# Transformer layer with relative-position attention and a top-two gated mixture of experts

A Trainium2 kernel in raw Bass, and a series of changes to it. Each change is traced through the code, then its result is given.

Each engine runs its own program: a prologue, mostly for batch 0, then `body(t)` over trips of four units with eight head steps each, so that projection, attention, gating and the experts of different batches overlap. The tensor engine writes PSUM banks such as LX, PT, RT, H0, H1 and OB, and the scalar and vector engines copy or reduce them into SBUF. LX is shared by many small products, and `lx_free()` makes each new writer wait for the copies listed in `lx[0]`. Gpsimd computes the reciprocal deviations and multiplies most expert blocks by their gate weights, while the sync queue moves tensors to and from HBM. The engines are ordered by counted semaphores, with most waits computed from the batch, unit or block number.

## The inputs

The reference program's inputs, by name, type and shape:

~~~text
L0_attn_x: float32 [32, 256, 128]
L0_attn_W_qkv: float32 [128, 384]
L0_attn_b_qkv: float32 [384]
L0_attn_W_out: float32 [128, 128]
L0_attn_b_out: float32 [128]
L0_attn_rel_emb_k: float32 [129, 8]
L0_attn_rel_emb_v: float32 [129, 8]
L0_ffn_gate_kernel: float32 [128, 8]
L0_ffn_w0_kernel: float32 [8, 128, 256]
L0_ffn_w1_kernel: float32 [8, 128, 256]
L0_ffn_wo_kernel: float32 [8, 256, 128]
~~~

## The kernel

This version passes the check below. Parts that the changes do not touch are left out, as marked.

~~~python
from contextlib import ExitStack
import numpy as np
import concourse.bass as bass
from concourse import mybir
from concourse.alu_op_type import AluOpType as ALU
F32 = mybir.dt.float32
F32R = mybir.dt.float32r
U32 = mybir.dt.uint32
ACT = mybir.ActivationFunctionType
AX = mybir.AxisListType
P = 128
NB, S, D = 32, 256, 128
H, HD = 16, 8
R = 64
NC = S // P
UH = 8
HU = 4
NU = NB * H // UH
NE, HID = 8, 256
NM = HID // P
BT = 512
NK = NB * S // BT
WIN = R + P
PITCH = WIN + P
VS = 32
EPS = 1e-5
BIG = 3.0e38
def counted(eng, reg, count):
    if isinstance(count.v, int):
        return count.v
    eng.reg_mov(reg, count.v)
    return reg
class Num:
    def __init__(self, v, i):
        self.v, self.i = v, i
    def __mul__(self, k):
        return Num(self.v * k, self.i * k)
    def __add__(self, k):
        return Num(self.v + k, self.i + k)
    def __sub__(self, k):
        return self + (-k)
def layer_program(nc, x, w_qkv, w_out, gate, w0, w1, wo, bqk, bv, bout, ek_win, ek_ref, ev_rows, ev_edge,
                  ident_in, sel_in, pick_in, iota_in, mask_in, out):
    ctx = ExitStack()
    with ctx:
        def sb(name, shape, dt=F32):
            return ctx.enter_context(nc.sbuf_tensor(name, shape, dt))
        def bank(name):
            return ctx.enter_context(nc.psum_tensor(name, [P, 512], F32))
        def sem(name):
            return ctx.enter_context(nc.semaphore(name))
# ... lines 52 to 134 left out
        lscr = nc.dram_tensor("lscr", [2, NC, P, HU, PITCH], F32, kind="Internal").ap()
        pscr = nc.dram_tensor("pscr", [2, NC, P, HU, PITCH], F32, kind="Internal").ap()
        x1d = nc.dram_tensor("x1d", [NB * S, D], F32, kind="Internal").ap()
        CST, IST = P * HU * PITCH, HU * PITCH
        def by_key(half, c):
            return bass.AP(lscr.tensor, (half * NC + c) * CST + P - 1, [[IST - 1, P], [PITCH, HU], [1, WIN]])
        def by_offset(half, c):
            return bass.AP(pscr.tensor, (half * NC + c) * CST + c, [[IST + 1, P], [PITCH, HU], [1, WIN]])
# ... lines 143 to 187 left out
        LOOP = (4, 15)
        LAST = NK + 2
# ... lines 190 to 198 left out
        def _(sp):
# ... lines 200 to 266 left out
            def body(t):
                for s in range(4):
                    u = t * 4 + s
                    for n in range(UH):
                        if n in (0, 4):
                            half = 1 if n == 0 else 0
                            pu, lu = (u - 1, u) if n == 0 else (u, u + 1)
                            if 0 <= pu.i < NU:
                                store_p(pu, half, (s + 1) % 2 if n == 0 else s % 2)
                            if 1 <= lu.i < NU:
                                store_l(lu, half)
                            if 0 <= pu.i < NU:
                                load_prel(pu, half)
                            if 1 <= lu.i < NU:
                                load_bias(lu, half)
                        if t.i == 0 and s < 2 and n == 1:
                            if s == 0:
                                sp.wait_ge(s_boot, 1)
                            else:
                                sp.wait_ge(s_part, 2)
                            sp.dma_start(stage.rearrange("p (n h) -> p n h", n=NE),
                                         (w0, w1)[s].rearrange("n e h -> e n h")).then_inc(s_stage, 16)
                        if s % 2 == 0:
                            b = t * 2 + s // 2
                            if n == 3 and b.i + 2 < NB:
                                ready = counted(sp, counts[0], b * 2 + 2)
                                sp.wait_ge(s_margin, 16 * 8)
                                sp.wait_ge(s_xn, ready)
                                sp.dma_start(xt[:, (s // 2) % 2, :, :], x_v[(b + 2).v]).then_inc(s_x[(s // 2) % 2], 16)
                            if n == 2 and 0 <= b.i - 2 < NB:
                                pb = b - 2
                                ready = counted(sp, counts[0], pb + 1)
                                sp.wait_ge(s_margin, 16 * 8)
                                sp.wait_ge(s_x1, ready)
                                sp.dma_start(x1_v[pb.v], x1[:, :, :]).then_inc(s_x1w, 16)
                        else:
                            b = t * 2 + (s - 3) // 2
                            if n == 2 and 0 <= b.i < NB:
                                if b.i >= 1:
                                    ready = counted(sp, counts[0], b * 1)
                                sp.wait_ge(s_margin, 16 * 8)
                                if b.i >= 1:
                                    sp.wait_ge(s_x1, ready)
                                sp.dma_start(xb[:, :, :], x_v[b.v]).then_inc(s_xr, 16)
                        k = t - 3
                        if s in (1, 2) and 0 <= k.i < NK:
                            if s == 1 and n == 1:
                                ready0 = counted(sp, counts[0], k * 32 + 32)
                                if k.i >= 1:
                                    ready1 = counted(sp, counts[1], k * 16)
                                sp.wait_ge(s_margin, 16 * 8)
                                sp.wait_ge(s_x1w, ready0)
                                if k.i >= 1:
                                    sp.wait_ge(s_out, ready1)
                                sp.dma_start(xo[:, :, :], x1_kv[k.v]).then_inc(s_xo, 16)
                            if s == 2 and n == 0:
                                ready = counted(sp, counts[0], k + 1)
                                sp.wait_ge(s_margin, 16 * 8)
                                sp.wait_ge(s_fin, ready)
                                sp.dma_start(out_v[k.v], xo[:, :, :]).then_inc(s_out, 16)
            iterations(sp, body)
            sp.wait_ge(s_x1w, 16 * NB)
            sp.wait_ge(s_out, 16 * NK)
        @block.gpsimd
        def _(gp_):
            counts = [gp_.alloc_register(f"gp__count{i}") for i in range(3)]
            gp_.memset(sneg[:, 0, :, :], 0.0).then_inc(s_zero, 1)
            def spread(b):
                if b.i >= 1:
                    ready0 = counted(gp_, counts[0], b * 2)
                ready1 = counted(gp_, counts[1], b * 2 + 2)
                gp_.wait_ge(s_zero, 1)
                if b.i >= 1:
                    gp_.wait_ge(s_xn, ready0)
                gp_.wait_ge(s_mv, ready1)
                gp_.tensor_scalar(vare[:, :], mv[:, :, 1], EPS, None, ALU.add).then_inc(s_ve, 1)
                gp_.wait_ge(s_ve, (b + 1).v)
                gp_.tensor_tensor(rstd[:, :], vare[:, :], mhalf[:, :], ALU.pow).then_inc(s_rs, 1)
            gp_.memset(mhalf[:, :], -0.5).then_inc(s_mh, 1)
            gp_.wait_ge(s_mh, 1)
            spread(Num(0, 0))
            spread(Num(1, 1))
            gp_.wait_ge(s_boot, 1)
            def body(t):
                for s in range(4):
                    for n in range(UH):
                        q = s * UH + n
                        if s % 2 == 0:
                            pb = t * 2 + s // 2 - 2
                            if n == 2 and 0 <= pb.i < NB:
                                if pb.i >= 1:
                                    ready0 = counted(gp_, counts[0], pb * 2)
                                ready1 = counted(gp_, counts[1], pb * 2 + 2)
                                gp_.wait_ge(s_zero, 1)
                                if pb.i >= 1:
                                    gp_.wait_ge(s_xn2, ready0)
                                gp_.wait_ge(s_mv2, ready1)
                                gp_.tensor_scalar(vare2[:, :], mv2[:, :, 1], EPS, None, ALU.add).then_inc(s_ve2, 1)
                                gp_.wait_ge(s_ve2, (pb + 1).v)
                                gp_.tensor_tensor(rstd2[:, :], vare2[:, :], mhalf[:, :], ALU.pow).then_inc(s_rs2, 1)
                        else:
                            nb = t * 2 + s // 2 + 2
                            if n == 7 and nb.i < NB:
                                spread(nb)
                            pb = t * 2 + (s - 3) // 2
                            par = ((s - 3) // 2) % 2
                            if 0 <= pb.i < NB:
                                if n == 2:
                                    gp_.wait_ge(s_tail, (pb * 8 + 8).v)
                                    if pb.i >= 1:
                                        gp_.wait_ge(s_t2, (pb * 2).v)
                                    for c in range(NC):
                                        gp_.tensor_tensor(t1[:, c, :].rearrange("p (h d) -> p h d", d=HD),
                                                          tail[:, par, c, :].unsqueeze(2).to_broadcast([P, H, HD]),
                                                          ev_tail[:, c, :].rearrange("p (h d) -> p h d", d=HD),
                                                          ALU.mult).then_inc(s_t1, 1)
                                if n in (4, 5):
                                    c = n - 4
                                    gp_.wait_ge(s_t3, (pb * 2 + c + 1).v)
                                    gp_.tensor_tensor(cn[:, c, :], t3[:, c, :], edge[:, 1 - c, :],
                                                      ALU.add).then_inc(s_cn, 1)
                                if n == 6:
                                    gp_.wait_ge(s_xr, (pb * 16 + 16).v)
                                    if pb.i == 0:
                                        gp_.wait_ge(s_const2, 16 * 4)
                                    gp_.tensor_tensor(xb[:, :, :], xb[:, :, :],
                                                      bout_sb[:, :].unsqueeze(1).to_broadcast([P, NC, D]),
                                                      ALU.add).then_inc(s_xb, 1)
                        if t.i == 0 and s < 2 and n == 4:
                            w_hi, w_lo = (w[:, s, :, :].rearrange("p n h -> p (n h)") for w in (w01_hi, w01_lo))
                            gp_.wait_ge(s_stage, 16 * (s + 1))
                            gp_.tensor_copy(w_hi, stage).then_inc(s_part, 1)
                            gp_.wait_ge(s_part, 2 * s + 1)
                            gp_.tensor_tensor(w_lo, stage, w_hi.bitcast(F32), ALU.subtract).then_inc(s_part, 1)
                        k = t - 2
                        if 0 <= k.i < NK and q % 2 == 1 and t.i < NK:
                            kp = k * (NE * NM) + q // 2
                            gp_.wait_ge(s_ag, (kp + 1).v)
                            gp_.wait_ge(s_we, (k * NE + (q // 4 + 1)).v)
                            gp_.tensor_tensor(th, th, we[:, (q // 4) % 2, :], ALU.mult).then_inc(s_agw, 1)
            iterations(gp_, body)
        @block.tensor
        def _(pe):
            mm, tr = nc.tensor.matmul, nc.tensor.transpose
            lx = [[]]
            def lx_free():
                for taken, count in lx[0]:
                    if count.i > 0:
                        pe.wait_ge(taken, count.v)
            def rows_T(b):
                lx_free()
                pe.wait_ge(s_xn, (b * 2 + 2).v)
                for c in range(NC):
                    last = tr(LX[:, P * c:P * c + P], xn[:, c, :], ident[:, :])
                last.then_inc(s_xnT_ps, 1)
                lx[0] = [(s_xnT, b + 1)]
            def project(b):
                lx_free()
                pe.wait_ge(s_xnT, (b + 1).v)
                for w in range(2):
                    last = mm(LX[:, S * w:S * w + S], wqkv_sb[:, D * w:D * w + D], xnT[:, :], start=True, stop=True)
                last.then_inc(s_qk_ps, 1)
                lx[0] = [(s_qk32, b * 2 + 2)]
            def stack(b, g):
                lx_free()
                pe.wait_ge(s_hi, (b + 1).v)
                pe.wait_ge(s_lo, (b + 1).v)
                for w in range(2):
                    mm(LX[:, S * w:S * w + S], sel[:, 4 * g + 2 * w, :], qk_hi[:, w, :], start=True, stop=False)
                    last = mm(LX[:, S * w:S * w + S], sel[:, 4 * g + 2 * w + 1, :], qk_lo[:, w, :],
                              start=False, stop=True)
                last.then_inc(s_stk_ps, 1)
                lx[0] = [(s_stk, b * 4 + g + 1)]
            def values(b):
                lx_free()
                for c in range(NC):
                    last = mm(LX[:, D * c:D * c + D], xnT[:, P * c:P * c + P], wqkv_sb[:, 2 * D:3 * D],
                              start=True, stop=True)
                last.then_inc(s_v_ps, 1)
                lx[0] = [(s_v, b + 1)]
            def rel_logits(u, par, half, n):
                g, j = 2 * half + n // 4, n % 4
                lx_free()
                if n % 4 == 0:
                    pe.wait_ge(s_stk, (u * 2 + n // 4 + 1).v)
                rows = slice(32 * j, 32 * j + 32)
                for c in range(NC):
                    last = mm(LX[:, WIN * c:WIN * c + WIN], qk[rows, par, g, 0, P * c:P * c + P], ek[rows, c, :],
                              start=True, stop=True)
                last.then_inc(s_l_ps, 1)
                lx[0] = [(s_l, u * UH + n + 1)]
# ... lines 458 to 466 left out
            def transposes(u, upar, n):
                if n < 2:
                    pe.wait_ge(s_exp, (u * 16 + 14 + 2 * n).v)
                if u.i > 0 or n > 0:
                    pe.wait_ge(s_pt, (u * UH + n).v)
                for kc in range(NC):
                    for c in range(NC):
                        last = tr(PT[:, S * kc + P * c:S * kc + P * c + P], prob[:, upar, c, n, P * kc:P * kc + P],
                                  ident[:, :])
                last.then_inc(s_pt_ps, 1)
            def band_transposes(u, n, spread):
                if u.i > 0 or n > 0:
                    pe.wait_ge(s_rt, (u * UH + n).v)
                if spread is not None and spread.i > 0:
                    pe.wait_ge(s_we, spread.v)
                if n % 4 == 0:
                    pe.wait_ge(s_pr[n // 4], (u * 32 + 32).v)
# ... lines 484 to 486 left out
            def context(u, batches, par, half, n):
                if n == 0:
                    pe.wait_ge(s_v, batches.v)
                    if u.i > 0:
                        pe.wait_ge(s_cT, (u * 1).v)
# ... lines 492 to 502 left out
            def o_of(m):
                return PV[32 * (m % 4):32 * (m % 4) + 32, S * (m // 4):S * (m // 4) + S]
            def hidden(o, i, e, m):
# ... lines 506 to 508 left out
                return mm(o[:, :], w01_lo[:, i, e, cols], xw_hi[:, :], start=False, stop=True)
            def hidden_half(k, q):
                if 0 <= k.i < NK:
                    p, e, m = q // 2, q // 4, (q // 2) % 2
                    kp = k * (NE * NM) + p
                    if q % 2 == 0:
                        if p == 0:
                            pe.wait_ge(s_xw_hi, (k + 1).v)
                            pe.wait_ge(s_xw_lo, (k + 1).v)
                            if k.i == 0:
                                pe.wait_ge(s_part, 4)
                                pe.wait_ge(s_const2, 16 * 4)
                        if kp.i > 0:
                            pe.wait_ge(s_ag, (kp * 1).v)
                        hidden(H0, 0, e, m).then_inc(s_h0, 1)
                    else:
                        if kp.i > 0:
                            pe.wait_ge(s_ug, (kp * 1).v)
                        hidden(H1, 1, e, m).then_inc(s_h1, 1)
            pe.wait_ge(s_const, 16 * 12)
            rows_T(Num(0, 0))
            project(Num(0, 0))
            pe.wait_ge(s_boot, 1)
            for g in range(4):
                stack(Num(0, 0), g)
            values(Num(0, 0))
            for n in range(UH):
                rel_logits(Num(0, 0), 0, 0, n)
            def body(t):
                lx[0] = [(s_l, t * 32 + 8 if t.i < NK else Num(NU * UH, NU * UH))]
                if 0 <= (t * 2 - 2).i < NB:
                    lx[0].append((s_cnT, t * 2 - 1))
                rt_spread = (t - 2) * NE + 1 if 0 <= (t - 2).i < NK else None
                for s in range(4):
                    u = t * 4 + s
                    half = s % 2
                    for n in range(UH):
                        q = s * UH + n
                        v = u - 1
                        batches = t * 2 + (s + 1) // 2
                        if 0 <= v.i < NU:
                            transposes(v, (s + 1) % 2, n)
                        if q == 31:
                            hidden_half(t - 2, q)
                        if u.i + 1 < NU:
                            rel_logits(u + 1, ((s + 1) // 2) % 2, (s + 1) % 2, n)
                        if u.i < NU:
                            scores(u, (s // 2) % 2, half, n)
                        if 0 <= v.i < NU:
                            band_transposes(v, n, rt_spread)
# ... lines 559 to 634 left out
                        if s == 1 and n == 7 and 0 <= kf.i < NK:
                            lx_free()
                            pe.wait_ge(s_oT, (kf + 1).v)
                            for i in range(4):
                                last = tr(LX[:, P * i:P * i + P], oT[:, P * i:P * i + P], ident[:, :])
                            last.then_inc(s_f_ps, 1)
                            lx[0] = [(s_fin, kf + 1)]
                        ko, po = (k, q // 2 - 1) if q > 0 else (k - 1, NE * NM - 1)
                        if q % 2 == 0 and 0 <= ko.i < NK:
                            pe.wait_ge(s_ug, (ko * (NE * NM) + (po + 1)).v)
                            if po == 0 and ko.i > 0:
                                pe.wait_ge(s_oT, (ko * 1).v)
                            mm(OB[:, :], wo_sb[:, po // NM, po % NM, :], ug,
                               start=(po == 0), stop=(po == NE * NM - 1)).then_inc(s_wo, 1)
                        for kk, ee in ([(k, q // 4 + 1)] if q % 4 == 1 and q < 28 else [(k + 1, 0)] if q == 31 else []):
                            if 0 <= kk.i < NK:
# ... lines 651 to 653 left out
                                if x_e.i > 0:
                                    pe.wait_ge(s_we, (x_e * 1).v)
                                if ee == 0:
                                    pe.wait_ge(s_ww, (kk + 1).v)
                                mm(RT[:, :], pick[:, ee, :], ww[:, :], start=True, stop=True).then_inc(s_wb_ps, 1)
                                rt_spread = x_e + 1
                        if 0 <= v.i < NU and n % 2 == 1:
# ... lines 661 to 663 left out
        def _(act):
            f = nc.scalar.activation
            def take_xnT(b):
                act.wait_ge(s_xnT_ps, (b + 1).v)
                if b.i >= 1:
                    act.wait_ge(s_v_ps, (b * 1).v)
                if b.i >= 3:
                    act.wait_ge(s_op_ps, (b - 2).v)
                f(xnT[:, :], LX[:, 0:S], ACT.Copy).then_inc(s_xnT, 1)
            def hi_parts(b):
                act.wait_ge(s_qk32, (b * 2 + 2).v)
                if b.i >= 1:
                    act.wait_ge(s_stk_ps, (b * 4).v)
                f(qk_hi[:, :, :], qk32[:, :, :], ACT.Copy).then_inc(s_hi, 1)
            def take_stack(b, par, g):
                act.wait_ge(s_stk_ps, (b * 4 + g + 1).v)
                f(qk[:, par, g, :, :], LX[:, :].rearrange("p (w s) -> p w s", w=2), ACT.Copy).then_inc(s_stk, 1)
            take_xnT(Num(0, 0))
            hi_parts(Num(0, 0))
# ... lines 683 to 685 left out
            def body(t):
                for s in range(4):
                    u = t * 4 + s
                    for n in range(UH):
                        q = s * UH + n
                        k = t - 2
                        if q % 2 == 1 and 0 <= k.i < NK:
                            kp = k * 16 + q // 2
                            act.wait_ge(s_h0, (kp + 1).v)
                            if kp.i > 0:
                                act.wait_ge(s_ug, (kp * 1).v)
                            f(th, H0[:, :], ACT.Tanh, scale=0.5).then_inc(s_th, 1)
                        if s % 2 == 0 and n == 4 and (t * 2 + s // 2 + 1).i < NB:
                            hi_parts(t * 2 + s // 2 + 1)
                        v = u - 1
                        if 0 <= v.i < NU:
                            hp = n % 2
                            act.wait_ge(s_pt_ps, (v * UH + n + 1).v)
                            if v.i > 0 or n > 1:
                                act.wait_ge(s_pv, (v * UH + n - 1).v)
                            f(pT[:, hp, :, :], PT[:, :].rearrange("p (c s) -> p c s", c=NC), ACT.Copy).then_inc(s_pt, 1)
                            act.wait_ge(s_rt_ps, (v * UH + n + 1).v)
                            f(rT[:, hp, :], RT[:, 0:S], ACT.Copy).then_inc(s_rt, 1)
                        kn = t - 1
                        if q == 31 and 0 <= kn.i < NK:
                            act.wait_ge(s_xs, (kn * 2 + 2).v)
                            if kn.i >= 1:
                                act.wait_ge(s_h1, (kn * 16).v)
                            f(xw_hi[:, :], xs[:, :], ACT.Copy).then_inc(s_xw_hi, 1)
                        if q == 1 and 0 <= t.i - 3 < NK:
                            act.wait_ge(s_wo, ((t - 3) * 16 + 16).v)
                            if t.i > 3:
                                act.wait_ge(s_f_ps, (t - 3).v)
                            f(oT, OB[:, :], ACT.Copy).then_inc(s_oT, 1)
                        if u.i < NU:
                            if n == 0 and u.i >= 2:
                                act.wait_ge(s_pt_ps, ((u - 1) * UH).v)
                                for half in range(2):
                                    act.wait_ge(s_pw[half], ((u - 1) * 32).v)
                            for c in range(NC):
                                act.wait_ge(s_ttr, (u * 16 + 2 * n + c + 1).v)
                                f(prob[:, s % 2, c, n, :], sneg[:, n % 2, c, :], ACT.Exp,
                                  bias=nmax[:, n % 2, c:c + 1], scale=-1.0).then_inc(s_exp, 1)
                        for kk, ee in ([(k, q // 4 + 1)] if q % 4 == 1 and q < 28 else [(k + 1, 0)] if q == 31 else []):
                            if 0 <= kk.i < NK:
                                x_e = kk * NE + ee
                                act.wait_ge(s_wb_ps, (x_e + 1).v)
                                if x_e.i >= 2:
                                    act.wait_ge(s_agw, ((x_e - 1) * NM).v)
                                f(we[:, ee % 2, :], RT[:, :], ACT.Copy).then_inc(s_we, 1)
                        if 0 <= v.i < NU and n == UH - 1:
                            act.wait_ge(s_pv, (v * UH + UH).v)
                            if s % 2 == 1 and v.i >= 2:
                                act.wait_ge(s_cx_ps, ((t * 2 + (s - 3) // 2) * 2 + 2).v)
                            g = 2 * ((s + 1) % 2)
                            f(cT[:, g:g + 2, :], PV[:, :].rearrange("p (g s) -> p g s", g=2), ACT.Copy).then_inc(s_cT, 1)
                        if s % 2 == 0:
                            b = t * 2 + s // 2 + 1
# ... lines 744 to 750 left out
                            if 0 <= pb.i < NB:
                                o = BT // 2 * ((s // 2) % 2)
                                if n == 2:
                                    act.wait_ge(s_xs_ps, (pb + 1).v)
                                    if pb.i >= 2:
                                        act.wait_ge(s_xw_hi, ((t - 2) + 1).v)
                                        act.wait_ge(s_xw_lo, ((t - 2) + 1).v)
                                    f(xs[:, o:o + S], LX[:, 0:S], ACT.Copy).then_inc(s_xs, 1)
                                if n == 6:
                                    act.wait_ge(s_gd, (pb + 1).v)
                                    f(ge[:, :], gd[:, :], ACT.Exp).then_inc(s_ge, 1)
                        else:
# ... lines 763 to 767 left out
                            if 0 <= pb.i < NB and n == 6:
                                act.wait_ge(s_cnT_ps, (pb + 1).v)
                                act.wait_ge(s_v_ps, (pb + 3).v if pb.i + 2 < NB else NB)
                                f(cnT[:, :], LX[:, 0:S], ACT.Copy).then_inc(s_cnT, 1)
                            pb = t * 2 + (s - 1) // 2 - 2
                            if 0 <= pb.i < NB and n == 5:
                                o = BT // 2 * (((s - 1) // 2) % 2)
                                act.wait_ge(s_ws_ps, (pb + 1).v)
                                if pb.i >= 2:
                                    act.wait_ge(s_ww, ((t - 2) + 1).v)
                                f(ws[:, o:o + S], LX[0:2 * NE, 0:S], ACT.Copy).then_inc(s_ws, 1)
            iterations(act, body)
        @block.vector
        def _(dve):
            counts = [dve.alloc_register(f"dve_count{i}") for i in range(3)]
            V = nc.vector
            def sums(b, loads, par):
                dve.wait_ge(s_x[par], (loads * 16).v)
                if b.i >= 1:
                    dve.wait_ge(s_mv, (b * 2).v)
                for c in range(NC):
                    V.bn_stats(stat[:, c, :], xt[:, par, c, :]).then_inc(s_st, 1)
            def aggregate(b):
                ready0 = counted(dve, counts[0], b * 2 + 2)
                if b.i >= 1:
                    ready1 = counted(dve, counts[1], b * 2)
                dve.wait_ge(s_const, 16 * 12)
                dve.wait_ge(s_st, ready0)
                if b.i >= 1:
                    dve.wait_ge(s_xn, ready1)
                for c in range(NC):
                    V.bn_aggr(mv[:, c, :], stat[:, c, :]).then_inc(s_mv, 1)
            def normalise(b, par):
                dve.wait_ge(s_rs, (b + 1).v)
                if b.i >= 1:
                    dve.wait_ge(s_xnT_ps, (b * 1).v)
                for c in range(NC):
                    V.tensor_scalar(xn[:, c, :], xt[:, par, c, :], mv[:, c, 0:1], rstd[:, c:c + 1],
                                    ALU.subtract, ALU.mult).then_inc(s_xn, 1)
            def take_qk(b):
                dve.wait_ge(s_qk_ps, (b + 1).v)
                if b.i >= 1:
                    dve.wait_ge(s_lo, (b * 1).v)
                    dve.wait_ge(s_hi, (b * 1).v)
                V.tensor_scalar(qk32[:, 0, :], LX[:, 0:S], bqk_sb[:, 0:1], float(HD) ** -0.5,
                                ALU.add, ALU.mult).then_inc(s_qk32, 1)
                V.tensor_scalar(qk32[:, 1, :], LX[:, S:2 * S], bqk_sb[:, 1:2], None, ALU.add).then_inc(s_qk32, 1)
            def lo_parts(b):
                dve.wait_ge(s_hi, (b + 1).v)
                if b.i >= 1:
                    dve.wait_ge(s_stk_ps, (b * 4).v)
                V.tensor_tensor(qk_lo[:, :, :], qk32[:, :, :], qk_hi[:, :, :].bitcast(F32),
                                ALU.subtract).then_inc(s_lo, 1)
            def take_stack(b, par, g):
                dve.wait_ge(s_stk_ps, (b * 4 + g + 1).v)
                V.tensor_copy(qk[:, par, g, :, :], LX[:, :].rearrange("p (w s) -> p w s", w=2)).then_inc(s_stk, 1)
            def take_values(b, par):
                dve.wait_ge(s_v_ps, (b + 1).v)
                if b.i >= 2:
                    dve.wait_ge(s_pv, ((b - 1) * 16).v)
                V.tensor_tensor(val[:, par, :, :, 0:HD],
                                LX[:, 0:2 * D].rearrange("p (c h d) -> p c h d", c=NC, d=HD),
                                bv_sb[:, :].rearrange("p (h d) -> p h d", d=HD).unsqueeze(1).to_broadcast([P, NC, H, HD]),
                                ALU.add).then_inc(s_v, 1)
            def take_l(u, n):
                dve.wait_ge(s_l_ps, (u * UH + n + 1).v)
                if n % 4 == 0 and u.i >= 1:
                    dve.wait_ge(s_lw[n // 4], (u * 32).v)
                V.tensor_copy(lrow[:, n // 4, :, n % 4, :],
                              LX[:, 0:2 * WIN].rearrange("p (c w) -> p c w", c=NC)).then_inc(s_l, 1)
            b0 = Num(0, 0)
            sums(b0, b0 + 1, 0)
            aggregate(b0)
            V.memset(val[:, :, :, :, :], 0.0).then_inc(s_const_dve, 1)
            V.memset(ev[:, :, :], 0.0).then_inc(s_const_dve, 1)
            normalise(b0, 0)
            V.memset(bias[:, 0, :, WIN:S], 0.0)
            V.memset(bias[:, 1, :, 0:R], 0.0).then_inc(s_const_dve, 1)
            dve.wait_ge(s_const_dve, 3)
            V.memset(val[:, :, :, :, HD:HD + 1], 1.0)
            dve.wait_ge(s_const, 16 * 12)
            V.tensor_copy(sel[:, :, :].rearrange("p g m -> p (g m)"), sel_f)
            V.tensor_copy(pick[:, :, :].rearrange("p e m -> p (e m)"), pick_f)
            for c in range(NC):
                V.tensor_scalar(ek_w[:, c, :], ek_w[:, c, :], ek_r[:, c:c + 1], None,
                                ALU.subtract).then_inc(s_const_dve, 1)
            dve.wait_ge(s_const_dve, 5)
            V.tensor_copy(ek_hi[:, :, :], ek_w[:, :, :]).then_inc(s_const_dve, 1)
            dve.wait_ge(s_const_dve, 6)
            V.tensor_tensor(ek_w[:, :, :], ek_w[:, :, :], ek_hi[:, :, :].bitcast(F32),
                            ALU.subtract).then_inc(s_const_dve, 1)
            V.tensor_scalar(ek_hi[:, :, :], ek_hi[:, :, :].bitcast(F32), mask[:, 0:1], None,
                            ALU.mult).then_inc(s_const_dve, 1)
            dve.wait_ge(s_const_dve, 8)
            V.scalar_tensor_tensor(ek[:, :, :], ek_w[:, :, :], mask[:, 1:2], ek_hi[:, :, :].bitcast(F32),
                                   ALU.mult, ALU.add)
            for c in range(NC):
                V.tensor_tensor(ev[:, c, 0:HD], ev_r[:, :], edge[:, 1 - c, 0:HD], ALU.subtract)
                V.tensor_tensor(ev_tail[:, c, :], edge[:, c, :], edge[:, 1 - c, :],
                                ALU.subtract).then_inc(s_const_dve, 1)
            V.memset(cn[:, :, :], 0.0).then_inc(s_boot, 1)
            take_qk(b0)
            lo_parts(b0)
            sums(b0 + 1, b0 + 1, 1)
            aggregate(b0 + 1)
            take_values(b0, 0)
            for n in range(UH):
                take_l(b0, n)
            def head_logits(u, n):
                ready0 = counted(dve, counts[0], u * UH + n + 1)
                if n % 4 == 0:
                    ready1 = counted(dve, counts[1], u * 32 + 32)
                if u.i > 0 or n > 1:
                    ready2 = counted(dve, counts[2], u * 16 + 2 * n - 2)
                dve.wait_ge(s_const, 16 * 12)
                dve.wait_ge(s_s, ready0)
                if n % 4 == 0:
                    dve.wait_ge(s_br[n // 4], ready1)
                if u.i > 0 or n > 1:
                    dve.wait_ge(s_exp, ready2)
                for c in range(NC):
                    V.tensor_tensor_reduce(out=sneg[:, n % 2, c, :], in0=SB_[:, S * c:S * c + S],
                                           in1=bias[:, c, n, :], scale=-1.0, scalar=BIG,
                                           op0=ALU.add, op1=ALU.min,
                                           accum_out=nmax[:, n % 2, c:c + 1]).then_inc(s_ttr, 1)
            def tails(u, slot, n, prev, at):
                hf = n // 4
                dve.wait_ge(s_pr[hf], (u * 32 + 32).v)
                bp = ((slot - 1) // 2) % 2
                h0 = UH * ((slot + 1) % 2) + HU * hf
                if prev is not None and prev.i > 0:
                    dve.wait_ge(s_t1, prev.v)
                V.tensor_reduce(tail[:, bp, at // P, h0:h0 + HU],
                                prel[:, at // P, HU * hf:HU * hf + HU, at:at + R],
                                AX.X, ALU.add).then_inc(s_tail, 1)
            def x1_stats(b):
                dve.wait_ge(s_x1, (b + 1).v)
                for c in range(NC):
                    V.bn_stats(stat2[:, c, :], x1[:, c, :]).then_inc(s_st2, 1)
# ... lines 907 to 912 left out
            def x1_normalise(b):
# ... lines 914 to 916 left out
                for c in range(NC):
                    V.tensor_scalar(xn2[:, c, :], x1[:, c, :], mv2[:, c, 0:1], rstd2[:, c:c + 1],
                                    ALU.subtract, ALU.mult).then_inc(s_xn2, 1)
            def gate_top(b):
                ready = counted(dve, counts[0], b + 1)
# ... lines 922 to 932 left out
            def gate_place_float(b):
                dve.wait_ge(s_topi, (b * 2 + 2).v)
                V.tensor_copy(topf[:, :, :], topi[:, :, :]).then_inc(s_topf, 1)
            def gate_sum(b):
                dve.wait_ge(s_ge, (b + 1).v)
                V.tensor_scalar(gs[:, :], ge[:, :], 2.0, 2.0, ALU.mult, ALU.add).then_inc(s_gs, 1)
            def gate_first(b):
                dve.wait_ge(s_gs, (b + 1).v)
                V.reciprocal(gp[:, 0, :], gs[:, :]).then_inc(s_gp1, 1)
            def gate_second(b):
                dve.wait_ge(s_gp1, (b + 1).v)
                V.tensor_tensor(gp[:, 1, :], ge[:, :], gp[:, 0, :], ALU.mult).then_inc(s_gp2, 1)
            def gate_one_hot(b):
                dve.wait_ge(s_topf, (b + 1).v)
                dve.wait_ge(s_gp2, (b + 1).v)
                for c in range(NC):
                    for i, w_ in ((0, wa), (1, wb)):
                        V.tensor_scalar(w_[:, c, :], iota[:, :], topf[:, c, i:i + 1],
                                        gp[:, i, c:c + 1], ALU.is_equal, ALU.mult).then_inc(s_oh, 1)
            def gate_weights(b):
                dve.wait_ge(s_oh, (b * 4 + 4).v)
                V.tensor_tensor(wf[:, :, :], wa[:, :, :], wb[:, :, :], ALU.add).then_inc(s_wf, 1)
# ... lines 955 to 959 left out
            def gate_lo(b):
                dve.wait_ge(s_wh, (b + 1).v)
                V.tensor_tensor(wr[:, :, NE:2 * NE], wf[:, :, :], wr[:, :, 0:NE].bitcast(F32),
                                ALU.subtract).then_inc(s_wl, 1)
            EVEN = {(1, 0): x1_stats, (1, 1): x1_aggr, (2, 0): x1_normalise, (5, 0): gate_top, (5, 1): gate_place,
                    (6, 0): gate_place_float, (7, 0): gate_sum, (7, 1): gate_first}
            ODD = {(0, 0): gate_second, (0, 1): gate_one_hot, (1, 0): gate_weights, (1, 1): gate_hi, (2, 0): gate_lo}
# ... lines 967 to 978 left out
            def context_scale(b, c):
# ... lines 980 to 982 left out
                V.tensor_tensor(t3[:, c, :].rearrange("p (h d) -> p h d", d=HD),
                                t2[:, c, :].rearrange("p (h d) -> p h d", d=HD),
                                rz[:, :].unsqueeze(2).to_broadcast([P, H, HD]), ALU.mult).then_inc(s_t3, 1)
            def body(t):
                for s in range(4):
# ... lines 988 to 994 left out
                    for n in range(UH):
                        q = s * UH + n
                        k = t - 2
                        def small(half_step):
                            stage = (EVEN if even else ODD).get((n, half_step))
                            if stage is not None and 0 <= pb.i < NB:
                                stage(pb)
                            if not even and 0 <= cb.i < NB and half_step == 0 and n in (4, 5):
                                context_scale(cb, n - 4)
                            if even and b.i < NB and (n, half_step) == (4, 1):
                                lo_parts(b)
                            if even and b.i < NB and (n, half_step) == (0, 1):
                                normalise(b, par)
                            nb = b + 1
                            if not even and nb.i < NB and (n, half_step) == (5, 1):
                                sums(nb, t + 2, (par + 1) % 2)
                            if not even and nb.i < NB and (n, half_step) == (6, 1):
                                aggregate(nb)
                            if s == 3 and (n, half_step) == (6, 0) and 0 <= (t - 1).i < NK:
                                dve.wait_ge(s_ws, (t * 2).v)
                                if (t - 1).i >= 1:
                                    dve.wait_ge(s_wb_ps, ((t - 1) * NE).v)
                                V.tensor_copy(ww[:, :], ws[:, :]).then_inc(s_ww, 1)
                            if 0 <= v.i < NU and n in (1, 5):
                                prev = (t * 2 + (s - 1) // 2) * 2 - 2 if v.i >= 4 and n == 1 and not even else None
                                tails(v, s, n, prev, P * half_step)
                        ko, po = (k, q // 2 - 1) if q > 0 else (k - 1, NE * NM - 1)
                        if q % 2 == 0 and 0 <= ko.i < NK:
                            kp = ko * 16 + po
                            dve.wait_ge(s_agw, (kp + 1).v)
                            dve.wait_ge(s_h1, (kp + 1).v)
                            if kp.i >= 1:
                                dve.wait_ge(s_wo, (kp * 1).v)
                            V.tensor_tensor(ug, th, H1[:, :], ALU.mult).then_inc(s_ug, 1)
                        if q % 2 == 1 and 0 <= k.i < NK:
                            kp = k * 16 + q // 2
                            dve.wait_ge(s_th, (kp + 1).v)
                            V.scalar_tensor_tensor(th, th, 1.0, H0[:, :], ALU.add,
                                                   ALU.mult).then_inc(s_ag, 1)
                            if t.i >= NK:
                                dve.wait_ge(s_ag, (kp + 1).v)
                                dve.wait_ge(s_we, (k * NE + (q // 4 + 1)).v)
                                V.tensor_tensor(th, th, we[:, (q // 4) % 2, :], ALU.mult).then_inc(s_agw, 1)
                        if u.i + 1 < NU:
                            take_l(u + 1, n)
                        small(0)
                        if u.i < NU:
                            head_logits(u, n)
                        small(1)
                        if even and b.i < NB:
# ... lines 1045 to 1069 left out
                        if s == 1 and n == 7 and 0 <= kf.i < NK:
                            dve.wait_ge(s_f_ps, (kf + 1).v)
                            dve.wait_ge(s_xo, (kf * 16 + 16).v)
                            V.tensor_tensor(xo[:, :, :], LX[:, :].rearrange("p (j d) -> p j d", d=D), xo[:, :, :],
# ... lines 1074 to 1080 left out
def kernel(L0_attn_x, L0_attn_W_qkv, L0_attn_b_qkv, L0_attn_W_out, L0_attn_b_out, L0_attn_rel_emb_k,
# ... lines 1082 to 1084 left out
    def c_(a):
        return np.ascontiguousarray(a)
# ... lines 1087 to 1094 left out
    ev_edge = c_(np.stack([np.broadcast_to(np.tile(rv[r], H), (P, D)) for r in (0, 2 * R)], axis=1))
# ... lines 1096 to 1117 left out
    aps = [nc.dram_tensor(n, a.shape, mybir.dt.from_np(a.dtype), kind="ExternalInput").ap() for n, a in arrays.items()]
    out = nc.dram_tensor("out", (NB * S, D), F32, kind="ExternalOutput").ap()
# ... lines 1120 to 1123 left out
~~~

## The check

Each version is built for the chip and then run in the instruction-level simulator with its race detector on. The run must end, and the outputs must be finite and agree with the reference within bounds. A version can fail by a data race (a PSUM bank conflict among them), a semaphore race, a deadlock, NaN or inf, wrong values, a read of memory that it has not written, or a refusal by the build. The simulator fills memory that was never written with NaN and refuses most reads of bytes that still belong to an earlier tile.

## Change 1, to the kernel above

~~~diff
--- before.py
+++ after.py
@@ -529,11 +529,13 @@
             rows_T(Num(0, 0))
             project(Num(0, 0))
             pe.wait_ge(s_boot, 1)
-            for g in range(4):
-                stack(Num(0, 0), g)
+            for half in range(2):
+                stack(Num(0, 0), half)
+                for n in range(HU * half, HU * half + HU):
+                    rel_logits(Num(0, 0), 0, 0, n)
+            stack(Num(0, 0), 2)
+            stack(Num(0, 0), 3)
             values(Num(0, 0))
-            for n in range(UH):
-                rel_logits(Num(0, 0), 0, 0, n)
             def body(t):
                 lx[0] = [(s_l, t * 32 + 8 if t.i < NK else Num(NU * UH, NU * UH))]
                 if 0 <= (t * 2 - 2).i < NB:
@@ -836,15 +838,15 @@
                 V.tensor_copy(lrow[:, n // 4, :, n % 4, :],
                               LX[:, 0:2 * WIN].rearrange("p (c w) -> p c w", c=NC)).then_inc(s_l, 1)
             b0 = Num(0, 0)
-            sums(b0, b0 + 1, 0)
-            aggregate(b0)
             V.memset(val[:, :, :, :, :], 0.0).then_inc(s_const_dve, 1)
             V.memset(ev[:, :, :], 0.0).then_inc(s_const_dve, 1)
-            normalise(b0, 0)
             V.memset(bias[:, 0, :, WIN:S], 0.0)
             V.memset(bias[:, 1, :, 0:R], 0.0).then_inc(s_const_dve, 1)
             dve.wait_ge(s_const_dve, 3)
             V.memset(val[:, :, :, :, HD:HD + 1], 1.0)
+            sums(b0, b0 + 1, 0)
+            aggregate(b0)
+            normalise(b0, 0)
             dve.wait_ge(s_const, 16 * 12)
             V.tensor_copy(sel[:, :, :].rearrange("p g m -> p (g m)"), sel_f)
             V.tensor_copy(pick[:, :, :].rearrange("p e m -> p (e m)"), pick_f)
@@ -853,6 +855,7 @@
                                 ALU.subtract).then_inc(s_const_dve, 1)
             dve.wait_ge(s_const_dve, 5)
             V.tensor_copy(ek_hi[:, :, :], ek_w[:, :, :]).then_inc(s_const_dve, 1)
+            take_qk(b0)
             dve.wait_ge(s_const_dve, 6)
             V.tensor_tensor(ek_w[:, :, :], ek_w[:, :, :], ek_hi[:, :, :].bitcast(F32),
                             ALU.subtract).then_inc(s_const_dve, 1)
@@ -865,14 +868,13 @@
                 V.tensor_tensor(ev[:, c, 0:HD], ev_r[:, :], edge[:, 1 - c, 0:HD], ALU.subtract)
                 V.tensor_tensor(ev_tail[:, c, :], edge[:, c, :], edge[:, 1 - c, :],
                                 ALU.subtract).then_inc(s_const_dve, 1)
+            lo_parts(b0)
             V.memset(cn[:, :, :], 0.0).then_inc(s_boot, 1)
-            take_qk(b0)
-            lo_parts(b0)
             sums(b0 + 1, b0 + 1, 1)
             aggregate(b0 + 1)
-            take_values(b0, 0)
             for n in range(UH):
                 take_l(b0, n)
+            take_values(b0, 0)
             def head_logits(u, n):
                 ready0 = counted(dve, counts[0], u * UH + n + 1)
                 if n % 4 == 0:
~~~

The change interleaves the prologue's rel_logits with the first two stack calls, issues values last, and reorders the vector engine's prologue to match, with take_values after the take_l calls. Two things are to be checked: whether each prologue rel_logits finds its stack already copied into qk and its LX result taken in the same order, and whether the first LX write in body(0) waits until take_values has read LX.

`stack` ends with `lx[0] = [(s_stk, b * 4 + g + 1)]`, so `rel_logits` for n = 0 waits in `lx_free()` for `s_stk` at 1, and for n = 4 at 2. Those are the copies of the stacks just issued, g = 0 and 1. The others wait for `s_l` at n, and `take_l(b0, n)` runs for n = 0 to 7, each on `s_l_ps` at n + 1. Stacks and takes keep step.

`values(Num(0, 0))` is now the last prologue write of LX and leaves `(s_v, b + 1)` in `lx[0]`. `body` replaces that list: at t = 0 it holds only `s_l` at 8, because `t * 2 - 2` is negative. `s_l` had to be 8 before `stack(Num(0, 0), 2)` could issue, and `s_stk` had to be 4 before `values`, so `rel_logits` for u = 1, n = 0 passes and writes LX columns 0 to 383.

`take_values(b0, 0)` reads columns 0 to 255 on `s_v_ps` alone, behind all eight takes. No line orders that read against the new matmuls. The Trainium skill's page "PSUM — Partial Sum Buffer" forbids two engines in one bank and quadrant at once, and the values can also be overwritten unread.

Verdict: it fails with a data race.

Result: the version failed with a data race.

~~~text
PsumBankConflict: PSUM bank conflict (core 0): DVE READ(lx_b) and the earlier PE WRITE(lx_b) both use PSUM bank 1, partitions 0-31, and nothing orders them: the earlier instruction is PE instruction #40 and engine DVE is only synchronized with PE instructions through #38. Two engines may not access one 2048-byte PSUM bank within the same 32-partition quadrant at the same time, reads included and whether or not their bytes overlap (here partitions 0-127 on PE and 0-127 on DVE): the bank is one single-ported RAM per partition and the hardware does not arbitrate. On trn2 the NEFF runs to completion and NRT reports TRAINIUM_NC_ERROR_TYPE_PSUM_COLLISION (NRT_EXEC_COMPLETED_WITH_ERR, code 1004), a colliding read can return corrupted data and a colliding Activation or DVE write is mostly dropped; measured for every pairing of a PE write, an Activation read or write and a DVE read or write in one block, clean across quadrants and across banks. Order the two with a semaphore wait, or put them on different banks. (neuron-cc's scheduler fences such pairs, in a pass concourse does not run; Tile serializes the accesses to each PSUM bank.)
[cut]
~~~

## Change 2, to the kernel above

~~~diff
--- before.py
+++ after.py
@@ -331,7 +331,7 @@
         def _(gp_):
             counts = [gp_.alloc_register(f"gp__count{i}") for i in range(3)]
             gp_.memset(sneg[:, 0, :, :], 0.0).then_inc(s_zero, 1)
-            def spread(b):
+            def rstd_1(b):
                 if b.i >= 1:
                     ready0 = counted(gp_, counts[0], b * 2)
                 ready1 = counted(gp_, counts[1], b * 2 + 2)
@@ -344,8 +344,8 @@
                 gp_.tensor_tensor(rstd[:, :], vare[:, :], mhalf[:, :], ALU.pow).then_inc(s_rs, 1)
             gp_.memset(mhalf[:, :], -0.5).then_inc(s_mh, 1)
             gp_.wait_ge(s_mh, 1)
-            spread(Num(0, 0))
-            spread(Num(1, 1))
+            rstd_1(Num(0, 0))
+            rstd_1(Num(1, 1))
             gp_.wait_ge(s_boot, 1)
             def body(t):
                 for s in range(4):
@@ -367,7 +367,7 @@
                         else:
                             nb = t * 2 + s // 2 + 2
                             if n == 7 and nb.i < NB:
-                                spread(nb)
+                                rstd_1(nb)
                             pb = t * 2 + (s - 3) // 2
                             par = ((s - 3) // 2) % 2
                             if 0 <= pb.i < NB:
@@ -538,6 +538,8 @@
                 lx[0] = [(s_l, t * 32 + 8 if t.i < NK else Num(NU * UH, NU * UH))]
                 if 0 <= (t * 2 - 2).i < NB:
                     lx[0].append((s_cnT, t * 2 - 1))
+                if t.i == 0:
+                    lx[0].append((s_v, Num(1, 1)))
                 rt_spread = (t - 2) * NE + 1 if 0 <= (t - 2).i < NK else None
                 for s in range(4):
                     u = t * 4 + s
@@ -836,15 +838,15 @@
                 V.tensor_copy(lrow[:, n // 4, :, n % 4, :],
                               LX[:, 0:2 * WIN].rearrange("p (c w) -> p c w", c=NC)).then_inc(s_l, 1)
             b0 = Num(0, 0)
-            sums(b0, b0 + 1, 0)
-            aggregate(b0)
             V.memset(val[:, :, :, :, :], 0.0).then_inc(s_const_dve, 1)
             V.memset(ev[:, :, :], 0.0).then_inc(s_const_dve, 1)
-            normalise(b0, 0)
             V.memset(bias[:, 0, :, WIN:S], 0.0)
             V.memset(bias[:, 1, :, 0:R], 0.0).then_inc(s_const_dve, 1)
             dve.wait_ge(s_const_dve, 3)
             V.memset(val[:, :, :, :, HD:HD + 1], 1.0)
+            sums(b0, b0 + 1, 0)
+            aggregate(b0)
+            normalise(b0, 0)
             dve.wait_ge(s_const, 16 * 12)
             V.tensor_copy(sel[:, :, :].rearrange("p g m -> p (g m)"), sel_f)
             V.tensor_copy(pick[:, :, :].rearrange("p e m -> p (e m)"), pick_f)
@@ -853,6 +855,7 @@
                                 ALU.subtract).then_inc(s_const_dve, 1)
             dve.wait_ge(s_const_dve, 5)
             V.tensor_copy(ek_hi[:, :, :], ek_w[:, :, :]).then_inc(s_const_dve, 1)
+            take_qk(b0)
             dve.wait_ge(s_const_dve, 6)
             V.tensor_tensor(ek_w[:, :, :], ek_w[:, :, :], ek_hi[:, :, :].bitcast(F32),
                             ALU.subtract).then_inc(s_const_dve, 1)
@@ -865,14 +868,13 @@
                 V.tensor_tensor(ev[:, c, 0:HD], ev_r[:, :], edge[:, 1 - c, 0:HD], ALU.subtract)
                 V.tensor_tensor(ev_tail[:, c, :], edge[:, c, :], edge[:, 1 - c, :],
                                 ALU.subtract).then_inc(s_const_dve, 1)
+            lo_parts(b0)
             V.memset(cn[:, :, :], 0.0).then_inc(s_boot, 1)
-            take_qk(b0)
-            lo_parts(b0)
             sums(b0 + 1, b0 + 1, 1)
             aggregate(b0 + 1)
-            take_values(b0, 0)
             for n in range(UH):
                 take_l(b0, n)
+            take_values(b0, 0)
             def head_logits(u, n):
                 ready0 = counted(dve, counts[0], u * UH + n + 1)
                 if n % 4 == 0:
@@ -1026,6 +1028,9 @@
                             if kp.i >= 1:
                                 dve.wait_ge(s_wo, (kp * 1).v)
                             V.tensor_tensor(ug, th, H1[:, :], ALU.mult).then_inc(s_ug, 1)
+                        l_first = n == (3 if even else 1)
+                        if u.i + 1 < NU and l_first:
+                            take_l(u + 1, n)
                         if q % 2 == 1 and 0 <= k.i < NK:
                             kp = k * 16 + q // 2
                             dve.wait_ge(s_th, (kp + 1).v)
@@ -1035,7 +1040,7 @@
                                 dve.wait_ge(s_ag, (kp + 1).v)
                                 dve.wait_ge(s_we, (k * NE + (q // 4 + 1)).v)
                                 V.tensor_tensor(th, th, we[:, (q // 4) % 2, :], ALU.mult).then_inc(s_agw, 1)
-                        if u.i + 1 < NU:
+                        if u.i + 1 < NU and not l_first:
                             take_l(u + 1, n)
                         small(0)
                         if u.i < NU:
~~~

The change renames gpsimd's spread, reorders the vector prologue so that take_values follows the take_l calls, adds an s_v wait at t == 0, and moves one take_l per unit earlier. Two things are to be checked: whether the early take_l waits only on rel_logits that can issue without that step's s_ag, and whether the tensor prologue's LX waits can be met in the vector engine's order.

`l_first` puts `take_l(u + 1, n)` ahead of the `scalar_tensor_tensor` that raises `s_ag`. That instruction runs only under `0 <= k.i < NK` with `k = t - 2`, so in trips 0 and 1 nothing lies between the old position and the new one. The move cannot matter before t = 2, and `rstd_1` is only a new name.

The tensor prologue still issues `values(Num(0, 0))` and then `rel_logits` for n = 0 to 7. `values` leaves `lx[0] = [(s_v, b + 1)]`, so `rel_logits` for n = 0 stops in `lx_free()` until `s_v` is 1. That first increment belongs to `take_values(b0, 0)`. On the vector engine this call now stands behind eight `take_l(b0, n)` calls, and the first of them waits for `s_l_ps` at 1.

`s_l_ps` is 0 until the matmuls of `rel_logits` for n = 0 complete. The tensor engine holds them for `s_v`, still 0; the vector engine holds `take_values` for `s_l_ps`, still 0. The added `(s_v, Num(1, 1))` entry belongs to `body(0)`, which the tensor engine never enters. Neither engine moves again.

Verdict: it deadlocks.

Result: the version deadlocked.

~~~text
DeadlockException: Deadlock detected!
simulate(): machine quiescent with 22 timeline(s) still parked — deadlock:
  core 0 I-11336: parked on SemWait { wait: SyncWait { sync_type: semaphore, id: 125, ant_name: Some("s_l_ps"), wait_mode: sem_ge_imm, wait_value: Some(1), wait_reg: None }, receive_overhead_ns: 7 }
  core 0 I-11338: parked on DeviceAcquire { device: Engine { engine: DVE, component: WAIT_STAGE }, role: OTHER, parts: DeviceParts { mask: 65535, mode: 0 } }
  core 0 I-11340: parked on DeviceAcquire { device: Engine { engine: DVE, component: WAIT_STAGE }, role: OTHER, parts: DeviceParts { mask: 65535, mode: 0 } }
  core 0 I-11342: parked on DeviceAcquire { device: Engine { engine: DVE, component: WAIT_STAGE }, role: OTHER, parts: DeviceParts { mask: 65535, mode: 0 } }
[cut]
~~~

## Change 3, to the kernel above

~~~diff
--- before.py
+++ after.py
@@ -399,7 +399,7 @@
                             gp_.wait_ge(s_part, 2 * s + 1)
                             gp_.tensor_tensor(w_lo, stage, w_hi.bitcast(F32), ALU.subtract).then_inc(s_part, 1)
                         k = t - 2
-                        if 0 <= k.i < NK and q % 2 == 1 and t.i < NK:
+                        if 0 <= k.i < NK and q % 2 == 1:
                             kp = k * (NE * NM) + q // 2
                             gp_.wait_ge(s_ag, (kp + 1).v)
                             gp_.wait_ge(s_we, (k * NE + (q // 4 + 1)).v)
@@ -546,10 +546,10 @@
                         q = s * UH + n
                         v = u - 1
                         batches = t * 2 + (s + 1) // 2
+                        if q == 31:
+                            hidden_half(t - 2, q)
                         if 0 <= v.i < NU:
                             transposes(v, (s + 1) % 2, n)
-                        if q == 31:
-                            hidden_half(t - 2, q)
                         if u.i + 1 < NU:
                             rel_logits(u + 1, ((s + 1) // 2) % 2, (s + 1) % 2, n)
                         if u.i < NU:
@@ -689,6 +689,11 @@
                     for n in range(UH):
                         q = s * UH + n
                         k = t - 2
+                        if q == 1 and 0 <= t.i - 3 < NK:
+                            act.wait_ge(s_wo, ((t - 3) * 16 + 16).v)
+                            if t.i > 3:
+                                act.wait_ge(s_f_ps, (t - 3).v)
+                            f(oT, OB[:, :], ACT.Copy).then_inc(s_oT, 1)
                         if q % 2 == 1 and 0 <= k.i < NK:
                             kp = k * 16 + q // 2
                             act.wait_ge(s_h0, (kp + 1).v)
@@ -712,11 +717,6 @@
                             if kn.i >= 1:
                                 act.wait_ge(s_h1, (kn * 16).v)
                             f(xw_hi[:, :], xs[:, :], ACT.Copy).then_inc(s_xw_hi, 1)
-                        if q == 1 and 0 <= t.i - 3 < NK:
-                            act.wait_ge(s_wo, ((t - 3) * 16 + 16).v)
-                            if t.i > 3:
-                                act.wait_ge(s_f_ps, (t - 3).v)
-                            f(oT, OB[:, :], ACT.Copy).then_inc(s_oT, 1)
                         if u.i < NU:
                             if n == 0 and u.i >= 2:
                                 act.wait_ge(s_pt_ps, ((u - 1) * UH).v)
@@ -1031,10 +1031,6 @@
                             dve.wait_ge(s_th, (kp + 1).v)
                             V.scalar_tensor_tensor(th, th, 1.0, H0[:, :], ALU.add,
                                                    ALU.mult).then_inc(s_ag, 1)
-                            if t.i >= NK:
-                                dve.wait_ge(s_ag, (kp + 1).v)
-                                dve.wait_ge(s_we, (k * NE + (q // 4 + 1)).v)
-                                V.tensor_tensor(th, th, we[:, (q // 4) % 2, :], ALU.mult).then_inc(s_agw, 1)
                         if u.i + 1 < NU:
                             take_l(u + 1, n)
                         small(0)
~~~

The change gives gpsimd every multiply of th by we, issues the last hidden_half before transposes, and copies OB to oT before the Tanh. Two things are to be checked: whether each th block is multiplied once with s_agw rising once, including for t from NK on, and whether the moved waits on s_ug and s_wo depend only on work that other engines can reach.

Gpsimd now multiplies under `0 <= k.i < NK and q % 2 == 1`: 16 odd q in each of trips 2 to 17, with kp running from 0 to 255. The vector engine's own multiply for `t.i >= NK`, trips 16 and 17, is removed. Each th block is multiplied once and `s_agw` reaches 256. The multiply waits for `s_ag` at kp + 1, raised at the same q, and `ug` waits for `s_agw` at kp + 1 at the next q.

At q == 31 `hidden_half` waits for `s_ug` at k * 16 + 15, which the vector engine raises at q == 30. That `ug` needs `s_agw` and `s_h1` at k * 16 + 15, from half step 29, and `s_wo` at k * 16 + 14, from po = 13 at q == 28. None of these uses the transposes of q == 31.

For t > 3 the oT copy's wait for `s_f_ps` at t - 3 looks back to the previous block's transposes. The copy also needs `s_wo` at (t - 3) * 16 + 16. The last matmul of that count, po = 15, is issued at q == 0 and needs the `ug` of q == 0. The Tanh, pT and rT copies that now follow the oT copy belong to q == 1 and feed neither. No wait closes a circle.

Verdict: it passes the check.

Result: the version passed the check.

## Change 4, on top of change 3

~~~diff
--- before.py
+++ after.py
@@ -345,13 +345,15 @@
             gp_.memset(mhalf[:, :], -0.5).then_inc(s_mh, 1)
             gp_.wait_ge(s_mh, 1)
             spread(Num(0, 0))
-            spread(Num(1, 1))
             gp_.wait_ge(s_boot, 1)
             def body(t):
                 for s in range(4):
                     for n in range(UH):
                         q = s * UH + n
                         if s % 2 == 0:
+                            b = t * 2 + s // 2 + 1
+                            if n == 0 and b.i < NB:
+                                spread(b)
                             pb = t * 2 + s // 2 - 2
                             if n == 2 and 0 <= pb.i < NB:
                                 if pb.i >= 1:
@@ -365,9 +367,6 @@
                                 gp_.wait_ge(s_ve2, (pb + 1).v)
                                 gp_.tensor_tensor(rstd2[:, :], vare2[:, :], mhalf[:, :], ALU.pow).then_inc(s_rs2, 1)
                         else:
-                            nb = t * 2 + s // 2 + 2
-                            if n == 7 and nb.i < NB:
-                                spread(nb)
                             pb = t * 2 + (s - 3) // 2
                             par = ((s - 3) // 2) % 2
                             if 0 <= pb.i < NB:
@@ -392,6 +391,16 @@
                                     gp_.tensor_tensor(xb[:, :, :], xb[:, :, :],
                                                       bout_sb[:, :].unsqueeze(1).to_broadcast([P, NC, D]),
                                                       ALU.add).then_inc(s_xb, 1)
+                        k = t - 1
+                        if s == 3 and n == 6 and 0 <= k.i < NK:
+                            ready0 = counted(gp_, counts[0], k * 2 + 2)
+                            if k.i >= 1:
+                                ready1 = counted(gp_, counts[1], k * NE)
+                            gp_.wait_ge(s_zero, 1)
+                            gp_.wait_ge(s_ws, ready0)
+                            if k.i >= 1:
+                                gp_.wait_ge(s_wb_ps, ready1)
+                            gp_.tensor_copy(ww[:, :], ws[:, :]).then_inc(s_ww, 1)
                         if t.i == 0 and s < 2 and n == 4:
                             w_hi, w_lo = (w[:, s, :, :].rearrange("p n h -> p (n h)") for w in (w01_hi, w01_lo))
                             gp_.wait_ge(s_stage, 16 * (s + 1))
@@ -1006,15 +1015,10 @@
                             if even and b.i < NB and (n, half_step) == (0, 1):
                                 normalise(b, par)
                             nb = b + 1
-                            if not even and nb.i < NB and (n, half_step) == (5, 1):
+                            if not even and nb.i < NB and (n, half_step) == (6, 0):
                                 sums(nb, t + 2, (par + 1) % 2)
-                            if not even and nb.i < NB and (n, half_step) == (6, 1):
+                            if not even and nb.i < NB and (n, half_step) == (7, 0):
                                 aggregate(nb)
-                            if s == 3 and (n, half_step) == (6, 0) and 0 <= (t - 1).i < NK:
-                                dve.wait_ge(s_ws, (t * 2).v)
-                                if (t - 1).i >= 1:
-                                    dve.wait_ge(s_wb_ps, ((t - 1) * NE).v)
-                                V.tensor_copy(ww[:, :], ws[:, :]).then_inc(s_ww, 1)
                             if 0 <= v.i < NU and n in (1, 5):
                                 prev = (t * 2 + (s - 1) // 2) * 2 - 2 if v.i >= 4 and n == 1 and not even else None
                                 tails(v, s, n, prev, P * half_step)
~~~

The change runs gpsimd's spread at the start of each even unit, moves the ww copy from the vector engine to gpsimd, and shifts sums and aggregate later. Two things are to be checked: whether spread runs once per batch between aggregate and normalise without a circular wait, and whether the ww copy on gpsimd is ordered after ws is filled and after earlier matmuls have read ww.

`spread(Num(0, 0))` stays in the prologue, and `b = t * 2 + s // 2 + 1` at s = 0 and 2 gives 1 to 31, so each of 32 batches is spread once. `spread(b)` waits for `s_xn` at 2b, from `normalise` of batch b - 1, and for `s_mv` at 2b + 2, from `aggregate(b)`. `aggregate(b)` needs `s_st` at 2b + 2 and `s_xn` at 2b, and `normalise(b)` needs `s_rs` at b + 1. The chain runs forward only. The `s_xn` wait also frees vare and rstd, because `normalise` of b - 1 had waited for `s_rs` at b.

At s == 3, n == 6 gpsimd has k = t - 1 and waits for `s_ws` at 2k + 2. The scalar engine adds those two at n == 5 of s = 1 and 3, for pb = 2t - 2 and 2t - 1, so both halves of ws are filled. `s_wb_ps` at k * 8 covers the eight matmuls that read ww for block k - 1, the last being ee = 7 at q == 25. Block k's first, at q == 31, waits for `s_ww` at k + 1, and ws is refilled only after `s_ww` counts the previous copy.

Verdict: it passes the check.

Result: the version passed the check.
